# A change to a kernel

A Trainium2 kernel in raw Bass. Each change is traced through the code before it is run; then its result is given, and at the end why.

## The inputs

From the reference program:

~~~python
kernel_name = 'mk_decoder_preln_d2_seqx_r4_84fe50'
~~~

The reference program's inputs, by name, type and shape:

~~~text
x: float32 [8, 256, 512]
ctx_512: float32 [8, 256, 128]
L0_attn_Wq: float32 [512, 512]
L0_attn_bq: float32 [512]
L0_attn_Wk: float32 [512, 512]
L0_attn_bk: float32 [512]
L0_attn_Wv: float32 [512, 512]
L0_attn_bv: float32 [512]
L0_attn_Wo: float32 [512, 512]
L0_attn_bo: float32 [512]
L0_ffn_w_gate: float32 [2048, 512]
L0_ffn_w_up: float32 [2048, 512]
L0_ffn_w_down: float32 [512, 2048]
L1_attn_Wx: float32 [512, 288]
L1_attn_Wg: float32 [512, 512]
L1_attn_bg: float32 [512]
L1_attn_Wo: float32 [512, 512]
L1_attn_A: float32 [32, 128]
L1_attn_Dp: float32 [32]
L1_xattn_Wq: float32 [512, 512]
L1_xattn_Wkv_expand: float32 [1024, 128]
L1_xattn_Wout: float32 [512, 512]
L1_ffn_W: float32 [512, 512]
L1_ffn_gate_w: float32 [8, 512]
L1_ffn_A: float32 [8, 16, 512]
L1_ffn_B: float32 [8, 512, 16]
~~~

## The kernel

This version passes the check below. Parts that the changes do not touch are left out, as marked.

~~~python
from contextlib import ExitStack
import concourse.bass as bass
from concourse import mybir
F32 = mybir.dt.float32
BF16 = mybir.dt.bfloat16
F16 = mybir.dt.float16
FP8 = mybir.dt.float8e4
I32 = mybir.dt.int32
ALU = mybir.AluOpType
ACT = mybir.ActivationFunctionType
AX = mybir.AxisListType
P = 128
EPS = 1e-5
MASKED = -1e30
# ... lines 15 to 20 stand in the diff
        self.engine, self.sem, self.n = engine, sem, 0
    def __call__(self, instruction):
# ... lines 23 to 25 left out
    def wait(self, mark=None):
        self.engine.wait_ge(self.sem, self.n if mark is None else mark)
class Banks:
    def __init__(self, engine):
        self.engine, self.reader = engine, {}
# ... lines 31 to 34 left out
    def read_by(self, b, sem, value):
        self.reader[b] = (sem, value)
# ... lines 37 to 39 left out
class Split:
    def __init__(self, high, low):
        self.high, self.low = high, low
    def view(self, f):
        return Split(f(self.high), f(self.low))
def product_terms(stationary, moving):
    return ((stationary.high, moving.high), (stationary.high, moving.low), (stationary.low, moving.high))
def build(nc, x, ctx_rows, ctx_cols, A, F, M, G, Xd, out):
    B, S, D = x.shape
    DC = D // P
    TT = S // P
    L = ctx_cols.shape[1]
    PAIRS = B // 2
    H1, HD1 = 16, 32
    H2, HD2, KV2 = 32, 16, 8
    I = F["gate"].shape[0]
    FB = I // 512
    FC = I // P
    NH, N = M["Wx_delta"].shape[1] // 2, P
# ... lines 59 to 61 left out
    top = ExitStack()
    with top:
        def sb(stack, name, shape, dt=F32):
            return stack.enter_context(nc.sbuf_tensor(name, shape, dt))
        numbers = []
        def sem(name, stack=top):
            semaphore = stack.enter_context(nc.semaphore(name))
            numbers.append(semaphore.num)
            return semaphore
# ... lines 71 to 79 left out
        bank = [top.enter_context(nc.psum_tensor(f"bank{i}", [P, 512], F32)) for i in range(8)]
        bank16 = [b[:, :].bitcast(BF16) for b in bank]
        bankh = [b[:, :].bitcast(F16) for b in bank]
        def product(out, pairs, start=True, stop=True):
            terms = [t for pair in pairs for t in product_terms(*pair)]
            for i, (a_, b_) in enumerate(terms):
                last = nc.tensor.matmul(out, a_, b_, start=(start and i == 0), stop=(stop and i == len(terms) - 1))
            return last
        def split_weight(stack, name, shape):
            return Split(sb(stack, name + "_h", shape, F16), sb(stack, name + "_l", shape, F16))
        ident = sb(top, "ident", [P, P])
        ident16 = sb(top, "ident16", [P, P], BF16)
# ... lines 92 to 98 stand in the diff
        XN = [sb(top, f"XN{s}", [P, TT, D]) for s in range(2)]
        XT = [Split(sb(top, f"XH{s}", [P, DC, S], F16), sb(top, f"XL{s}", [P, DC, S], F16))
              for s in range(2)]
        stats = sb(top, "stats", [P, TT, 6])
        mv = [sb(top, f"mv{s}", [P, TT, 2]) for s in range(2)]
        var = [sb(top, f"var{s}", [P, TT]) for s in range(2)]
        rstd = [sb(top, f"rstd{s}", [P, TT]) for s in range(2)]
        QKS = [sb(top, f"QKS{s}", [P, 4 * DC * S], F16) for s in range(2)]
        QK = [Split(*(QKS[s][:, i * 2 * DC * S:(i + 1) * 2 * DC * S].rearrange("p (c a k) -> p c a k", c=DC, a=2)
# ... lines 108 to 115 stand in the diff
        done_dve, done_act, done_pool = sem("done_dve"), sem("done_act"), sem("done_pool")
        setup = sem("setup")
        with nc.Block() as block:
            @block.gpsimd
            def _(pool):
                own = Own(pool, done_pool)
                own(nc.gpsimd.memset(ident[:], 0.0))
                own(nc.gpsimd.memset(ident16[:], 0.0))
                own(nc.gpsimd.memset(identh[:], 0.0))
                own(nc.gpsimd.memset(hide_qk[:], 0.0))
# ... lines 126 to 135 stand in the diff
                for m in (ident, ident16, identh):
                    own(nc.gpsimd.affine_select(out=m[:], in_=m[:], compare_op=ALU.not_equal, fill=1.0, base=0,
                                                pattern=[[-1, P]], channel_multiplier=1))
                own(nc.gpsimd.affine_select(out=hide_qk[:], in_=hide_qk[:], compare_op=ALU.is_ge, fill=MASKED,
# ... lines 140 to 150 stand in the diff
                self.rstd_ready = sem(f"{name}_rstd_ready", st)
                self.xn_ready = sem(f"{name}_xn_ready", st)
                self.xt_ps = sem(f"{name}_xt_ps", st)
                self.xh_ready = sem(f"{name}_xh_ready", st)
                self.xt_ready = sem(f"{name}_xt_ready", st)
        def dve_norm(dve, own, n, s):
            for t in range(TT):
                own(nc.vector.bn_stats(stats[:, t, :], X[s][:, t, :]))
            own.wait()
            for t in range(TT):
                own(nc.vector.bn_aggr(mv[s][:, t, :], stats[:, t, :]))
            own.wait()
            nc.vector.tensor_scalar_add(var[s][:], mv[s][:, :, 1], EPS).then_inc(n.var_ready, 1)
            dve.wait_ge(n.rstd_ready, s + 1)
            for t in range(TT):
                nc.vector.tensor_scalar(XN[s][:, t, :], X[s][:, t, :], mv[s][:, t, 0:1], rstd[s][:, t:t + 1],
                                        ALU.subtract, ALU.mult).then_inc(n.xn_ready, 1)
        def pool_norm(pool, n, s):
            pool.wait_ge(n.var_ready, s + 1)
            nc.gpsimd.tensor_tensor(rstd[s][:], var[s][:], minus_half[:], ALU.pow).then_inc(n.rstd_ready, 1)
# ... lines 171 to 184 left out
        def dve_transposed(dve, s, xh_ready, xt_ready):
            for t in range(TT):
                dve.wait_ge(xh_ready, TT * s + t + 1)
                cols = slice(t * P, (t + 1) * P)
# ... lines 189 to 198 stand in the diff
                self.v_ps = sem(f"{name}_v_ps", st)
                self.vh_ready = sem(f"{name}_vh_ready", st)
# ... lines 201 to 209 stand in the diff
                self.pl_ready = sem(f"{name}_pl_ready", st)
                self.pv_done = sem(f"{name}_pv_done", st)
                self.o_ready = sem(f"{name}_o_ready", st)
                self.ot_ps = sem(f"{name}_ot_ps", st)
                self.oh_ready = sem(f"{name}_oh_ready", st)
                self.ot_ready = sem(f"{name}_ot_ready", st)
                self.y_ps = sem(f"{name}_y_ps", st)
                self.bias_done = sem(f"{name}_bias_done", st)
                self.x_done = sem(f"{name}_x_done", st)
            UNITS = 12
            def pe_front(self, pe, banks, s):
# ... lines 221 to 234 left out
                for t in range(TT):
# ... lines 236 to 240 left out
                    product(bank[t][:, :], [(src(k).view(lambda t_: t_[:, cols]), self.wv.view(lambda t_: t_[:, k, :]))
                                            for k in range(steps)], start=(self.bv is None)).then_inc(self.v_ps, 1)
                    banks.read_by(t, self.v_ready, TT * s + t + 1)
                pe.wait_ge(self.qk_ready, DC * s + DC)
                for u in range(self.UNITS):
                    b, j = 2 + u % 2, u % 4
                    rows = slice(32 * j, 32 * j + 32)
# ... lines 248 to 254 left out
                    else:
# ... lines 256 to 259 left out
                        last = nc.tensor.matmul(
                            bank[b][:, :].rearrange("p (c k) -> p c k", c=2)[:, :, P:S], ident16[:],
                            broadcast(hide_qk[:, :], 1, 2), start=False, stop=True)
                    last.then_inc(self.s_ps, 1)
                    banks.read_by(b, self.s_max, self.UNITS * s + u + 1)
            LAG = 3
# ... lines 266 to 291 stand in the diff
                    banks.read_by(b, self.p_ready, n + 1)
                def values(n):
                    s, h = n // H1, n % H1
# ... lines 295 to 306 left out
                def project(s):
                    for t in range(TT):
                        pe.wait_ge(self.ot_ready, TT * s + t + 1)
                        banks.take(2 + t)
                        cols = slice(t * P, (t + 1) * P)
                        product(bank[2 + t][:, :], [(XT[s].view(lambda t_: t_[:, c, cols]),
# ... lines 313 to 321 stand in the diff
                    if n == self.TURN:
                        pe_transpose(pe, banks, 0, XN, self.o_ready, lambda t: DC, self.ot_ps, self.ot_ready)
                    if n == self.TURN + 3:
                        project(0)
                for n in range(2 * H1 - self.LAG, 2 * H1):
# ... lines 327 to 329 left out
            def act_front(self, act, s):
                n = self.n
                act_transposed(act, s, n.xt_ps, n.xh_ready)
                for c in range(DC):
# ... lines 334 to 338 left out
                    else:
                        nc.scalar.activation(QK[s].high[:, c, 0, :], bank[b][:, 0:S], ACT.Identity,
                                             bias=self.bq[:, c:c + 1])
                        nc.scalar.activation(QK[s].high[:, c, 1, :], bank[b][:, S:2 * S], ACT.Identity,
                                             bias=self.bk[:, c:c + 1]).then_inc(self.qh_ready, 1)
                for t in range(TT):
                    act.wait_ge(self.v_ps, TT * s + t + 1)
# ... lines 346 to 356 stand in the diff
                    nc.scalar.activation(PR[n % 4][:, 0:S + P], bank[4 + n % 2][:, 0:S + P], ACT.Exp,
                                         scale=HD1 ** -0.5).then_inc(self.p_ready, 1)
# ... lines 359 to 361 left out
            def dve_front(self, dve, own, s):
                dve_norm(dve, own, self.n, s)
                dve_transposed(dve, s, self.n.xh_ready, self.n.xt_ready)
                for c in range(DC):
                    b = 6 + c % 2
                    dve.wait_ge(self.qh_ready, DC * s + c + 1)
                    if self.bq is None:
                        nc.vector.tensor_tensor(QK[s].low[:, c, :, :],
                                                bank[b][:, :].rearrange("p (a k) -> p a k", a=2),
                                                QK[s].high[:, c, :, :], ALU.subtract).then_inc(self.qk_ready, 1)
                    else:
                        nc.vector.scalar_tensor_tensor(QK[s].low[:, c, 0, :], bank[b][:, 0:S], self.bq[:, c:c + 1],
                                                       QK[s].high[:, c, 0, :], ALU.add, ALU.subtract)
                        nc.vector.scalar_tensor_tensor(QK[s].low[:, c, 1, :], bank[b][:, S:2 * S],
                                                       self.bk[:, c:c + 1], QK[s].high[:, c, 1, :], ALU.add,
                                                       ALU.subtract).then_inc(self.qk_ready, 1)
                for t in range(TT):
                    dve.wait_ge(self.vh_ready, TT * s + t + 1)
                    nc.vector.tensor_tensor(V1[s][:, t, :, 1, 0:HD1], bank[t][:, :].rearrange("p (h d) -> p h d", h=H1),
                                            V1[s][:, t, :, 0, 0:HD1], ALU.subtract).then_inc(self.v_ready, 1)
                for u in range(self.UNITS):
                    b, j = 2 + u % 2, u % 4
                    dve.wait_ge(self.s_ps, self.UNITS * s + u + 1)
                    heads = NM[s][:, :, 0:H1].rearrange("p t (c j) -> p t c j", j=4)
                    if u < 4:
                        nc.vector.tensor_reduce(heads[:, 0, :, j], bank[b][:, :].rearrange("p (c k) -> p c k", c=DC),
                                                AX.X, ALU.max, negate=True).then_inc(self.s_max, 1)
                    else:
                        c = 2 * ((u - 4) // 4)
# ... lines 391 to 401 stand in the diff
                    dve.wait_ge(self.pv_done, 4 * C + 4)
                    o = bank[6 + C % 2][:, 0:TT * 4 * (HD1 + 1)].rearrange("p (t j d) -> p t j d", t=TT, j=4)
# ... lines 404 to 406 left out
                    own.wait()
                    nc.vector.tensor_tensor(
                        XN[s][:, :, c * P:(c + 1) * P].rearrange("p t (j d) -> p t j d", j=4), o[:, :, :, 0:HD1],
                        broadcast(RS[:, :, 0:4], 3, HD1), ALU.mult).then_inc(self.o_ready, 1)
                def residual(s):
                    if self.bo is not None:
                        dve.wait_ge(self.bias_done, s + 1)
                    for t in range(TT):
# ... lines 415 to 420 stand in the diff
                        dve.wait_ge(self.pv_done, n - 3)
                    cols = slice(0, S + P)
                    nc.vector.tensor_tensor(PX[n % 4].low[:, cols], PR[n % 4][:, cols], PX[n % 4].high[:, cols],
                                            ALU.subtract).then_inc(self.pl_ready, 1)
# ... lines 425 to 429 left out
                        residual(0)
                normalise(2 * DC - 1)
# ... lines 432 to 443 stand in the diff
                    if n >= 4:
                        pool.wait_ge(self.pv_done, n - 3)
                    nc.gpsimd.tensor_scalar(PX[n % 4].high[:, 0:S + P], PR[n % 4][:, 0:S + P], 1.0, 0.0, ALU.mult,
                                            ALU.add).then_inc(self.ph_ready, 1)
        class Loader:
            def __init__(self, st, name, items, stage):
                self.items = items
                self.stage = stage
                self.loaded = [sem(f"{name}_loaded{i}", st) for i in range(len(stage))]
                self.high_ready = sem(f"{name}_high", st)
                self.low_ready = sem(f"{name}_low", st)
            def staged(self, i):
                dst = self.items[i][0].high
# ... lines 457 to 462 left out
            def sp(self, sp):
                for i, (_, src) in enumerate(self.items):
                    n = len(self.stage)
                    if i >= n:
                        sp.wait_ge(self.low_ready, i - n + 1)
                    sp.dma_start(self.staged(i), src).then_inc(self.loaded[i % n], 16)
            def act(self, act):
                for i, (w, _) in enumerate(self.items):
                    n = len(self.stage)
                    act.wait_ge(self.loaded[i % n], 16 * (i // n + 1))
                    nc.scalar.copy(w.high, self.staged(i)).then_inc(self.high_ready, 1)
            def dve(self, dve):
                for i, (w, _) in enumerate(self.items):
                    dve.wait_ge(self.high_ready, i + 1)
                    nc.vector.tensor_tensor(w.low, self.staged(i), w.high, ALU.subtract).then_inc(self.low_ready, 1)
        def whole(w):
            return w.view(lambda t_: t_[:, :, :] if len(t_.shape) == 3 else t_[:, :])
        l0 = ExitStack()
        with l0:
            wq, wk, wv, wo = (split_weight(l0, f"l0_{n}", [P, DC, D]) for n in ("wq", "wk", "wv", "wo"))
            bq, bk = (sb(l0, f"l0_{n}", [P, DC]) for n in ("bq", "bk"))
            bv, bo = split_weight(l0, "l0_bv", [P, D]), sb(l0, "l0_bo", [P, D])
# ... lines 485 to 489 left out
            with quant:
# ... lines 491 to 512 left out
                with nc.Block() as block:
                    @block.sync
                    def _(sp):
                        loader.sp(sp)
                        for i, (src, _, _) in enumerate(units):
                            if i >= 2:
                                sp.wait_ge(raw_free, i - 1)
                            dst = raw[i % 2][:, :].rearrange("p (a k) -> p a k", a=src.shape[1])
                            sp.dma_start(dst, src).then_inc(raw_in[i % 2], 16)
                    @block.scalar
                    def _(act):
# ... lines 524 to 527 left out
                        for i, (_, name, g) in enumerate(units):
                            for half in range(2):
                                act.wait_ge(w_ps, 2 * i + half + 1)
                                src = bank16[(2 * i + half) % 4]
                                if name == "down":
                                    dst = down16[:, 8 * half:8 * half + 8, g * P:(g + 1) * P]
                                    src = src.rearrange("p (k n) -> p k n", k=8)
                                else:
                                    w = gate16 if name == "gate" else up16
                                    dst = w[:, 2 * half:2 * half + 2, g * 512:(g + 1) * 512]
# ... lines 538 to 559 left out
                    def _(dve):
                        own = Own(dve, done_dve)
                        loader.dve(dve)
                        for i in range(U):
# ... lines 564 to 568 left out
                            own.wait()
                            own(nc.vector.tensor_scalar(q_max[:], q_max[:], TINY, HUGE, ALU.max, ALU.min))
                            own.wait()
                            own(nc.vector.tensor_scalar(q_e[:].bitcast(I32), q_max[:].bitcast(I32), EXPONENT, None,
                                                        ALU.bitwise_and))
                            own.wait()
# ... lines 575 to 577 left out
                            own.wait()
                            nc.vector.tensor_tensor(blocks(qy), blocks(src), broadcast(q_inv[:], 2, BLOCK),
                                                    ALU.mult).then_inc(raw_free, 1)
# ... lines 581 to 583 left out
                            own.wait()
                            own(nc.vector.tensor_scalar(qc[:], qc[:], 1.0, ALIGN / 2, ALU.max, ALU.mult))
                            own.wait()
                            own(nc.vector.tensor_tensor(qy[:], qy[:], qc[:], ALU.add))
                            own.wait()
                            own(nc.vector.tensor_tensor(qy[:], qy[:], qc[:], ALU.subtract))
                            own.wait()
                            own(nc.vector.tensor_scalar(qy[:], qy[:], 6.0, -6.0, ALU.min, ALU.max))
                            own.wait()
                            if i >= 2:
                                dve.wait_ge(w_ps, 2 * (i - 1))
                            nc.vector.tensor_tensor(blocks(w16[i % 2]), blocks(qy), broadcast(q_sc[:], 2, BLOCK),
                                                    ALU.mult).then_inc(w16_ready, 1)
                            dve.wait_ge(w16_ready, i + 1)
                        own.wait()
                        dve.sem_clear(done_dve)
            clear(numbers[before:])
# ... lines 601 to 619 stand in the diff
                def _(pool):
                    for s in range(2):
                        nc.gpsimd.memset(V2[s][:], 0.0).then_inc(prep, 1)
                    nc.gpsimd.memset(low_rows[:], 0.0).then_inc(prep, 1)
                    pool.wait_ge(prep, 3)
                    for s in range(2):
                        nc.gpsimd.memset(V2[s][:, :, :, 0, HD2:HD2 + 1], 1.0).then_inc(prep, 1)
                    for i, r in enumerate((32, 96)):
# ... lines 628 to 635 stand in the diff
                x_in="SP: X", ctx_in="SP: KR", val_in="SP: V2", krh_ready="", ks_ready="", xs_ready="DVE: XS",
                qs_ps="PE: 8 of 32 transposed", qs_ready="ACT: they are in QS", vh_ready="", v_ready="", ph_ready="", pl_ready="", s_ps="PE: scores [query, key] of a pair of heads",
                s_max="DVE: their maxima", nm_ready="", nm_ps="", nmt_ready="", st_ps="", p_ready="", pv_done="",
                o_ready="DVE: a chunk of 8 heads normalised", x_done="Pool: X updated")
            c2s = {n: sem(f"xattn_{n}", l0) for n in names}
            fs = {n: sem(f"ffn_{n}", l0) for n in (
                "xq_ready", "xqt_ps", "xqt_ready", "gu_ps", "silu_ready", "in_done", "iq_ready", "iqt_ps",
                "iqt_ready", "down_ps", "x_done")}
            stored = sem("l0_stored", l0)
            loop_sems = numbers[first:]
            def quantise(dve, own, src, nb, dst):
# ... lines 647 to 650 left out
                own.wait()
                own(nc.vector.tensor_scalar(m, m, TINY, HUGE, ALU.max, ALU.min))
                own.wait()
                own(nc.vector.tensor_scalar(e.bitcast(I32), m.bitcast(I32), EXPONENT, None, ALU.bitwise_and))
                own.wait()
# ... lines 656 to 658 left out
                own.wait()
                own(nc.vector.tensor_tensor(blocks(Z8[:, 0:n]), blocks(src), broadcast(inv, 2, BLOCK), ALU.mult,
                                            saturate=False))
                own.wait()
                own(nc.vector.tensor_scalar(Z16[:, 0:n], Z8[:, 0:n], 7.5 / 64, -7.5 / 64, ALU.min, ALU.max))
                own.wait()
                return nc.vector.tensor_tensor(blocks(dst), blocks(Z16[:, 0:n]), broadcast(sc, 2, BLOCK), ALU.mult)
            with nc.Fori(0, PAIRS) as it:
                with nc.Block() as block:
                    @block.sync
                    def _(sp):
                        for s in range(2):
                            n = 2 * it + s
                            sp.dma_start(X[s][:, :, :], x[bass.ds(n, 1)].rearrange("a (t p) d -> p (a t) d", p=P)
                                         ).then_inc(c2s["x_in"], 16)
                            sp.wait_ge(c2s["x_in"], 16 * (s + 1))
                            for t in range(TT):
# ... lines 676 to 681 stand in the diff
                                sp.wait_ge(c2s["ks_ready"], s)
                            for u in range(P // HD2):
                                sp.dma_start(KR[HD2 * u:HD2 * (u + 1), :, :],
                                             ctx_cols[bass.ds(n, 1)].rearrange("a (g d) k -> (a d) g k", d=HD2)
                                             ).then_inc(c2s["ctx_in"], 16)
                        for s in range(2):
                            n = 2 * it + s
                            sp.wait_ge(fs["x_done"], TT * s + TT)
                            sp.dma_start(Xd[bass.ds(n, 1)].rearrange("a (t p) d -> p (a t) d", p=P), X[s][:, :, :]
                                         ).then_inc(stored, 16)
                        sp.wait_ge(stored, 32)
                    @block.tensor
                    def _(pe):
# ... lines 695 to 698 left out
                        def x_front(s):
# ... lines 700 to 712 left out
                            for u in range(32):
                                t, g, i, b = u // 16, (u % 16) // 2, u % 2, 2 + u % 2
                                rows = slice(64 * i, 64 * i + 64)
# ... lines 716 to 732 left out
                        def x_scores(n):
                            s, h, b = n // H2, n % H2, 4 + n % 2
                            g, pair, i = h // 4, h // 2, h % 2
                            rows = slice(64 * i, 64 * i + 64)
# ... lines 737 to 877 left out
                    def _(dve):
# ... lines 879 to 883 left out
                        for s in range(2):
# ... lines 885 to 896 left out
                            part = lambda t, i: XS[:, t, :, :].rearrange("p h (a r d) -> p h a r d", a=2, r=2)[
# ... lines 898 to 951 left out
                        def product(T):
                            for fb in range(FB):
                                g = T * FB + fb
                                dve.wait_ge(fs["silu_ready"], g + 1)
                                if fb == 0:
                                    own.wait()
                                nc.vector.tensor_tensor(IN[T % 2][:, fb * 512:(fb + 1) * 512], SG[g % 2][:, :],
                                                        bank[4 + g % 2][:, :], ALU.mult).then_inc(fs["in_done"], 1)
                            dve.wait_ge(fs["in_done"], (T + 1) * FB)
                            if T:
                                dve.wait_ge(fs["iqt_ps"], 2 * T)
                            else:
                                dve.wait_ge(fs["xqt_ps"], 2 * TT)
                                dve.wait_ge(fs["xq_ready"], 2)
                            quantise(dve, own, IN[T % 2][:, :], I // BLOCK, IQ[T % 2][:, :]
                                     ).then_inc(fs["iq_ready"], 1)
                            dve.wait_ge(fs["iq_ready"], T + 1)
# ... lines 969 to 978 left out
                        own.wait()
                        dve.sem_clear(done_dve)
                    @block.gpsimd
# ... lines 982 to 987 stand in the diff
                        def add_mixed(s):
# ... lines 989 to 1003 left out
        l1 = ExitStack()
        with l1:
# ... lines 1006 to 1012 left out
            xq_w = split_weight(l1, "xq_w", [P, DC, D])
            xkv_w = split_weight(l1, "xkv_w", [P, 2, D])
            xo_w = split_weight(l1, "xo_w", [P, DC, D])
# ... lines 1016 to 1021 left out
            BT = [split_weight(l1, f"BT{s}", [P, S]) for s in range(2)]
            CS = [sb(l1, f"CS{s}", [P, S]) for s in range(2)]
            db = [sb(l1, f"db{s}", [2 * NH, S], F16) for s in range(2)]
            pickh = sb(l1, "pickh", [2 * NH, NH, P], F16)
# ... lines 1026 to 1032 stand in the diff
            GT = [sb(l1, f"GT{s}", [P, TT, D]) for s in range(2)]
            LG = sb(l1, "LG", [P, TT, E])
            m1, m2 = sb(l1, "m1", [P, TT]), sb(l1, "m2", [P, TT])
            t1, t2, pick1, pick2, ex = (sb(l1, n, [P, TT, E]) for n in ("t1", "t2", "pick1", "pick2", "ex"))
# ... lines 1037 to 1042 left out
            with prep1:
# ... lines 1044 to 1050 left out
              with nc.Block() as block:
                @block.sync
                def _(sp):
                    loader.sp(sp)
                    sp.wait_ge(loader.low_ready, len(loader.items))
                @block.scalar
                def _(act):
                    pairs = [(A_T[:, :], M["A"]), (g_b[:, :], M["bg"].partition_broadcast(P)),
                             (d_p[:, :], M["Dp"].partition_broadcast(P))]
                    for dst, src in pairs:
                        act.dma_start(dst, src).then_inc(w1_in, 16)
# ... lines 1062 to 1064 left out
                def _(pool):
                    nc.gpsimd.memset(pickh[:], 0.0).then_inc(pickh_made, 1)
                    for fold in range(2):
                        pool.wait_ge(pickh_made, fold + 1)
                        nc.gpsimd.affine_select(out=pickh[:], in_=pickh[:], compare_op=ALU.not_equal, fill=1.0,
                                                base=-NH * fold, pattern=[[-1, NH], [0, P]],
                                                channel_multiplier=1).then_inc(pickh_made, 1)
                @block.vector
                def _(dve):
# ... lines 1074 to 1077 left out
                    for i in range(2):
                        nc.vector.memset(DA[i][:, :, 0:1], 0.0).then_inc(done_dve, 1)
# ... lines 1080 to 1083 left out
            x_in, ctx_in = sem("l1_x_in", l1), sem("l1_ctx_in", l1)
            nm_ = Norm(l1, "ssm")
            ms = {n: sem(f"ssm_{n}", l1) for n in (
                "bc_ps", "bc_ready", "b_low_ready", "db_ps", "dbh_ready", "db_ready", "gate_ps", "gate_z", "gate_ready",
                "z_ps", "w_ready", "e_ready", "l_ready", "delta_ready", "da_ready", "dd_ready", "hs_ready",
# ... lines 1089 to 1096 stand in the diff
            stored = sem("l1_stored", l1)
            loop_sems = numbers[first:]
            with nc.Fori(0, PAIRS) as it:
                with nc.Block() as block:
                    @block.sync
                    def _(sp):
                        for s in range(2):
                            n = 2 * it + s
                            sp.dma_start(X[s][:, :, :], Xd[bass.ds(n, 1)].rearrange("a (t p) d -> p (a t) d", p=P)
                                         ).then_inc(x_in, 16)
                            sp.wait_ge(x_in, 16 * (s + 1))
                            if s:
# ... lines 1109 to 1114 stand in the diff
                            sp.dma_start(out[bass.ds(n, 1)].rearrange("a (t p) d -> p (a t) d", p=P), X[s][:, :, :]
                                         ).then_inc(stored, 16)
                        sp.wait_ge(stored, 32)
# ... lines 1118 to 1284 left out
                    def _(dve):
# ... lines 1286 to 1419 left out
                        own.wait()
                        dve.sem_clear(done_dve)
                    @block.gpsimd
                    def _(pool):
                        for s in range(2):
                            pool_norm(pool, nm_, s)
                        for s in range(2):
                            pool.wait_ge(nm_.xt_ps, TT * s + TT)
                            nc.gpsimd.tensor_tensor(
# ... lines 1429 to 1431 left out
                                ALU.mult).then_inc(ms["skip_ready"], 1)
                        def square(G):
                            pool.wait_ge(ms["delta_ready"], G + 1)
                            if G >= 2:
                                pool.wait_ge(ms["hs_ready"], G - 1)
                            nc.gpsimd.tensor_tensor(DD[G % 2][:, :, :], Zs[G % 3][:, :, :], Zs[G % 3][:, :, :],
                                                    ALU.mult).then_inc(ms["dd_ready"], 1)
                        def times_c(G):
                            heads = HS[G % 2][:, HG // 2:HG, :]
                            pool.wait_ge(ms["hs_ready"], G + 1)
# ... lines 1442 to 1444 left out
                        for G in range(2 * NG):
                            if G >= 1:
                                times_c(G - 1)
                            if G + 1 < 2 * NG:
                                square(G + 1)
# ... lines 1450 to 1455 stand in the diff
                clear(loop_sems)
def kernel(**inputs):
# ... lines 1458 to 1467 left out
    B, S, D = w["x"].shape
# ... lines 1469 to 1474 left out
    F = {n: dram(f"f_{n}", w[f"L0_ffn_w_{n}"]) for n in ("gate", "up", "down")}
# ... lines 1476 to 1489 left out
~~~

## The check

Each version is built for the chip and then run in the instruction-level simulator with its race detector on. The run must end, and the outputs must be finite and agree with the reference within bounds. A version can fail by a data race, a semaphore race, a deadlock, NaN or inf, wrong values, a read of memory that it has not written, or a refusal by the build. The simulator fills memory that was never written with NaN and refuses most reads of bytes that still belong to an earlier tile.

## Change 1, to the kernel above

~~~diff
--- before.py
+++ after.py
@@ -15,6 +15,7 @@
 EXPONENT = 0x7F800000
 BLOCK = 32
 TINY, HUGE = 2.0 ** -100, 2.0 ** 120
+RANGE = 256.0
 ALIGN = 1.5 * 2.0 ** 23
 class Own:
     def __init__(self, engine, sem):
@@ -92,7 +93,6 @@
         identh = sb(top, "identh", [P, P], F16)
         hide_qk = sb(top, "hide_qk", [P, P], BF16)
         hide_kq = sb(top, "hide_kq", [P, P], BF16)
-        pick = sb(top, "pick", [P, 32, P], BF16)
         minus_half = sb(top, "minus_half", [P, TT])
         ones = sb(top, "ones", [P, 1])
         X = [sb(top, f"X{s}", [P, TT, D]) for s in range(2)]
@@ -108,8 +108,8 @@
                       for i in range(2))) for s in range(2)]
         V1 = [sb(top, f"V1{s}", [P, TT, H1, 2, HD1 + 1], F16) for s in range(2)]
         NM = [sb(top, f"NM{s}", [P, TT, 32]) for s in range(2)]
-        NMH = [sb(top, f"NMH{s}", [P, TT, 4, 32], BF16) for s in range(2)]
-        NMT = [sb(top, f"NMT{s}", [P, S], BF16) for s in range(2)]
+        NQ = [Split(sb(top, f"NQH{s}", [32, S], F16), sb(top, f"NQL{s}", [32, S], F16))
+              for s in range(2)]
         PR = [sb(top, f"PR{i}", [P, 512]) for i in range(4)]
         PX = [Split(sb(top, f"PH{i}", [P, 512], F16), sb(top, f"PL{i}", [P, 512], F16)) for i in range(4)]
         RS = sb(top, "RS", [P, TT, 8])
@@ -126,10 +126,9 @@
                 own(nc.gpsimd.memset(hide_kq[:], 0.0))
                 own(nc.gpsimd.memset(minus_half[:], -0.5))
                 own(nc.gpsimd.memset(ones[:], 1.0))
-                own(nc.gpsimd.memset(pick[:], 0.0))
                 for s in range(2):
                     own(nc.gpsimd.memset(V1[s][:], 0.0))
-                    own(nc.gpsimd.memset(NMH[s][:], 0.0))
+                    own(nc.gpsimd.memset(NM[s][:], 0.0))
                 own.wait()
                 for s in range(2):
                     own(nc.gpsimd.memset(V1[s][:, :, :, 0, HD1:HD1 + 1], 1.0))
@@ -140,11 +139,7 @@
                                             base=0, pattern=[[-1, P]], channel_multiplier=1))
                 own(nc.gpsimd.affine_select(out=hide_kq[:], in_=hide_kq[:], compare_op=ALU.is_ge, fill=MASKED,
                                             base=0, pattern=[[1, P]], channel_multiplier=-1))
-                for third in range(4):
-                    own(nc.gpsimd.affine_select(out=pick[:], in_=pick[:], compare_op=ALU.not_equal, fill=1.0,
-                                                base=-32 * third, pattern=[[-1, 32], [0, P]],
-                                                channel_multiplier=1))
-                    own.wait()
+                own.wait()
         class Norm:
             def __init__(self, st, name):
                 self.var_ready = sem(f"{name}_var_ready", st)
@@ -189,10 +184,15 @@
                 nc.vector.tensor_tensor(XT[s].low[:, :, cols], bank[t][:, :].rearrange("p (c k) -> p c k", c=DC),
                                         XT[s].high[:, :, cols], ALU.subtract).then_inc(xt_ready, 1)
         class Causal:
-            def __init__(self, st, name, wq, wk, wv, wo, bq=None, bk=None, bv=None, bo=None, cross=False):
+            def __init__(self, st, name, stack, wq, wk, wv, wo, bq=None, bk=None, bv=None, bo=None, cross=False,
+                         free=None):
                 self.n = Norm(st, name)
                 self.wq, self.wk, self.wv, self.wo = wq, wk, wv, wo
                 self.bq, self.bk, self.bv, self.bo, self.cross = bq, bk, bv, bo, cross
+                self.stack, self.free = stack, free
+                self.stack_in = [sem(f"{name}_stack_in{s}", st) for s in range(2)]
+                self.max_in = [sem(f"{name}_max_in{s}", st) for s in range(2)]
+                self.rest_ready = sem(f"{name}_rest_ready", st)
                 self.qk_ps = sem(f"{name}_qk_ps", st)
                 self.qh_ready = sem(f"{name}_qh_ready", st)
                 self.qk_ready = sem(f"{name}_qk_ready", st)
@@ -201,9 +201,9 @@
                 self.v_ready = sem(f"{name}_v_ready", st)
                 self.s_ps = sem(f"{name}_s_ps", st)
                 self.s_max = sem(f"{name}_s_max", st)
-                self.nm_ready = sem(f"{name}_nm_ready", st)
                 self.nm_ps = sem(f"{name}_nm_ps", st)
-                self.nmt_ready = sem(f"{name}_nmt_ready", st)
+                self.nqh_ready = sem(f"{name}_nqh_ready", st)
+                self.nq_ready = sem(f"{name}_nq_ready", st)
                 self.st_ps = sem(f"{name}_st_ps", st)
                 self.p_ready = sem(f"{name}_p_ready", st)
                 self.ph_ready = sem(f"{name}_ph_ready", st)
@@ -266,26 +266,23 @@
             TURN = H1 + 5
             def pe_back(self, pe, banks):
                 def maxima(s):
-                    pe.wait_ge(self.nm_ready, s + 1)
+                    pe.wait_ge(self.s_max, self.UNITS * (s + 1))
                     banks.take(s)
                     for t in range(TT):
-                        last = nc.tensor.transpose(bank16[s][:, t * P:(t + 1) * P],
-                                                   NMH[s][:, t, :, :].rearrange("p a h -> p (a h)"), ident16[:])
+                        last = nc.tensor.transpose(bank[s][0:32, t * P:(t + 1) * P], NM[s][:, t, :], ident[:])
                     last.then_inc(self.nm_ps, 1)
-                    banks.read_by(s, self.nmt_ready, s + 1)
-                    pe.wait_ge(self.nmt_ready, s + 1)
-                    pe.wait_ge(self.v_ready, TT * s + TT)
+                    banks.read_by(s, self.nq_ready, s + 1)
                 def scores(n):
                     s, h, b = n // H1, n % H1, 4 + n % 2
-                    c, j = h // 4, h % 4
-                    rows = slice(32 * j, 32 * j + 32)
+                    if h == 0:
+                        pe.wait_ge(self.stack_in[s], 16 * 24)
+                        pe.wait_ge(self.max_in[s], 16 * 2)
+                        pe.wait_ge(self.rest_ready, 2 * s + 2)
+                        pe.wait_ge(self.v_ready, TT * s + TT)
                     banks.take(b)
-                    q, k = (QK[s].view(lambda t_: t_[rows, c, i, :]) for i in range(2))
-                    product(bank[b][:, 0:S], [(k.view(lambda t_: t_[:, 0:P]), q)], stop=False)
-                    product(bank[b][:, S:S + P], [(k.view(lambda t_: t_[:, P:S]), q.view(lambda t_: t_[:, P:S]))],
-                            start=False, stop=False)
-                    nc.tensor.matmul(bank[b][:, 0:S], pick[:, h, :], NMT[s][:, :], start=False, stop=False)
-                    nc.tensor.matmul(bank[b][:, S:S + P], pick[:, h, :], NMT[s][:, P:S], start=False, stop=False)
+                    q, k = self.stack[s][:, 0, h, :], self.stack[s][:, 1, h, :]
+                    nc.tensor.matmul(bank[b][:, 0:S], k[:, 0:P], q, start=True, stop=False)
+                    nc.tensor.matmul(bank[b][:, S:S + P], k[:, P:S], q[:, P:S], start=False, stop=False)
                     diagonal = bank[b][:, :].rearrange("p (a k) -> p a k", a=2)[:, :, 0:P]
                     nc.tensor.matmul(diagonal, ident16[:], broadcast(hide_kq[:, :], 1, 2), start=False,
                                      stop=True).then_inc(self.st_ps, 1)
@@ -313,9 +310,9 @@
                                                      self.wo.view(lambda t_: t_[:, c, :])) for c in range(DC)]
                                 ).then_inc(self.y_ps, 1)
                         banks.read_by(2 + t, self.x_done, TT * s + t + 1)
+                for s in range(2):
+                    maxima(s)
                 for n in range(2 * H1):
-                    if n % H1 == 0:
-                        maxima(n // H1)
                     scores(n)
                     if n >= self.LAG:
                         values(n - self.LAG)
@@ -346,11 +343,10 @@
                     nc.scalar.copy(V1[s][:, t, :, 0, 0:HD1], bank[t][:, :].rearrange("p (h d) -> p h d", h=H1)
                                    ).then_inc(self.vh_ready, 1)
             def act_back(self, act):
+                for s in range(2):
+                    act.wait_ge(self.nm_ps, s + 1)
+                    nc.scalar.mul(NQ[s].high[:, :], bank[s][0:32, 0:S], 1 / RANGE).then_inc(self.nqh_ready, 1)
                 for n in range(2 * H1):
-                    s, h = n // H1, n % H1
-                    if h == 0:
-                        act.wait_ge(self.nm_ps, s + 1)
-                        nc.scalar.copy(NMT[s][:, :], bank16[s][:, 0:S]).then_inc(self.nmt_ready, 1)
                     act.wait_ge(self.st_ps, n + 1)
                     if n >= 4:
                         act.wait_ge(self.pl_ready, n - 3)
@@ -391,11 +387,6 @@
                         nc.vector.tensor_reduce(heads[:, 1, c:c + 2, j],
                                                 bank[b][:, :].rearrange("p (c k) -> p c k", c=2),
                                                 AX.X, ALU.max, negate=True).then_inc(self.s_max, 1)
-                dve.wait_ge(self.s_max, self.UNITS * s + self.UNITS)
-                own(nc.vector.tensor_copy(NMH[s][:, :, 0, 0:H1], NM[s][:, :, 0:H1]))
-                own.wait()
-                nc.vector.tensor_tensor(NMH[s][:, :, 1, 0:H1], NM[s][:, :, 0:H1], NMH[s][:, :, 0, 0:H1],
-                                        ALU.subtract).then_inc(self.nm_ready, 1)
             def dve_back(self, dve, own):
                 def normalise(C):
                     s, c = C // DC, C % DC
@@ -415,6 +406,10 @@
                         dve.wait_ge(self.y_ps, TT * s + t + 1)
                         nc.vector.tensor_tensor(X[s][:, t, :], X[s][:, t, :], bank[2 + t][:, :],
                                                 ALU.add).then_inc(self.x_done, 1)
+                for s in range(2):
+                    dve.wait_ge(self.nqh_ready, s + 1)
+                    nc.vector.scalar_tensor_tensor(NQ[s].low[:, :], bank[s][0:32, 0:S], 1 / RANGE, NQ[s].high[:, :],
+                                                   ALU.mult, ALU.subtract).then_inc(self.nq_ready, 1)
                 for n in range(2 * H1):
                     dve.wait_ge(self.ph_ready, n + 1)
                     if n >= 4:
@@ -432,12 +427,37 @@
                 dve_transposed(dve, 1, self.oh_ready, self.ot_ready)
                 residual(1)
                 dve.wait_ge(self.x_done, 2 * TT)
+            def sp_stack(self, sp, s):
+                sp.wait_ge(self.qk_ready, DC * s + DC)
+                if self.free is not None:
+                    sp.wait_ge(*self.free)
+                high, low = (part[:, :, :, :].rearrange("p c a k -> p a c k") for part in (QK[s].high, QK[s].low))
+                for j in range(4):
+                    rows = slice(32 * j, 32 * j + 32)
+                    dst = self.stack[s].rearrange("p a (c j) k -> p a c j k", j=4)[:, :, :, j, :]
+                    for slot, q, k in ((0, high, high), (1, low, high), (2, high, low)):
+                        to = slice(32 * slot, 32 * slot + 32)
+                        sp.dma_start(dst[to, 0], q[rows, 0]).then_inc(self.stack_in[s], 16)
+                        sp.dma_start(dst[to, 1], k[rows, 1]).then_inc(self.stack_in[s], 16)
+            def sp_maxima(self, sp, s):
+                sp.wait_ge(self.nq_ready, s + 1)
+                sp.wait_ge(self.rest_ready, 2 * s + 1)
+                for i, part in enumerate((NQ[s].high, NQ[s].low)):
+                    sp.dma_start(self.stack[s][96 + i:97 + i, 0, :, :], part[0:H1, :]).then_inc(self.max_in[s], 16)
             def pool_part(self, pool, s):
                 pool_norm(pool, self.n, s)
                 if self.bo is not None:
                     pool.wait_ge(self.n.xn_ready, TT * s + TT)
                     nc.gpsimd.tensor_tensor(X[s][:, :, :], X[s][:, :, :], broadcast(self.bo[:, :], 1, TT),
                                             ALU.add).then_inc(self.bias_done, 1)
+            def pool_stack(self, pool):
+                pool.wait_ge(*((self.bias_done, 2) if self.bo is not None else (self.n.rstd_ready, 2)))
+                if self.free is not None:
+                    pool.wait_ge(*self.free)
+                for s in range(2):
+                    for i, value in enumerate((0.0, RANGE)):
+                        nc.gpsimd.memset(self.stack[s][96:P, i, :, :], value).then_inc(self.rest_ready, 1)
+                        pool.wait_ge(self.rest_ready, 2 * s + i + 1)
             def pool_back(self, pool):
                 for n in range(2 * H1):
                     pool.wait_ge(self.p_ready, n + 1)
@@ -601,19 +621,24 @@
             work = sb(l0, "work", [P, 4096])
             XS = work[:, 0:2048].bitcast(F16).rearrange("p (t h r) -> p t h r", t=TT, h=H2)
             QS = [QKS[s][:, :].rearrange("p (h k) -> p h k", k=S) for s in range(2)]
-            KR = work[:, 2048:4096].rearrange("p (g k) -> p g k", g=KV2)
-            KRH = sb(l0, "KRH", [P, KV2, S], F16)
+            stack0 = sb(l0, "stack0", [P, 4096])
+            stacks = [w_[:, :].bitcast(F16).rearrange("p (a h k) -> p a h k", a=2, h=H1) for w_ in (stack0, work)]
+            KR = stack0[:, 0:2048].rearrange("p (g k) -> p g k", g=KV2)
+            KRH = stack0[:, 2048:3072].bitcast(F16).rearrange("p (g k) -> p g k", g=KV2)
             KS = [sb(l0, f"KS{s}", [P, KV2, S], F16) for s in range(2)]
             low_rows = sb(l0, "low_rows", [P, 1])
             VR = [sb(l0, f"VR{s}", [P, TT, KV2, HD2]) for s in range(2)]
             V2 = [sb(l0, f"V2{s}", [P, TT, KV2, 2, HD2 + 1], F16) for s in range(2)]
-            SG = [sb(l0, f"SG{i}", [P, 512]) for i in range(2)]
+            SG = [stack0[:, 3072 + 512 * i:3584 + 512 * i] for i in range(2)]
             IN = [work[:, 0:I]] * 2
             IQ = [work[:, I:I + I // 2].bitcast(BF16)] * 2
             IQT = [work[:, I + I // 2:2 * I].bitcast(BF16).rearrange("p (f n) -> p f n", f=FC)] * 2
-            Z8 = sb(l0, "Z8", [P, I], FP8)
-            Z16 = sb(l0, "Z16", [P, I], BF16)
+            Z8 = stack0[:, 0:I // 4].bitcast(FP8)
+            Z16 = stack0[:, 512:512 + I // 2].bitcast(BF16)
             a_max, a_e, a_inv, a_sc = (sb(l0, n, [P, I // BLOCK]) for n in ("a_max", "a_e", "a_inv", "a_sc"))
+            pick = sb(l0, "pick", [P, 32, P], BF16)
+            NMH = [sb(l0, f"NMH{s}", [P, TT, 4, 32], BF16) for s in range(2)]
+            NMT = [sb(l0, f"NMT{s}", [P, S], BF16) for s in range(2)]
             prep = sem("prep", l0)
             with nc.Block() as block:
                 @block.gpsimd
@@ -628,8 +653,17 @@
                         pool.wait_ge(prep, 5 + i)
                         nc.gpsimd.memset(low_rows[r:r + 32, :], -1.0).then_inc(prep, 1)
                     pool.wait_ge(prep, 7)
+                    nc.gpsimd.memset(pick[:], 0.0).then_inc(prep, 1)
+                    for s in range(2):
+                        nc.gpsimd.memset(NMH[s][:], 0.0).then_inc(prep, 1)
+                    pool.wait_ge(prep, 10)
+                    for i in range(4):
+                        nc.gpsimd.affine_select(out=pick[:], in_=pick[:], compare_op=ALU.not_equal, fill=1.0,
+                                                base=-32 * i, pattern=[[-1, 32], [0, P]],
+                                                channel_multiplier=1).then_inc(prep, 1)
+                        pool.wait_ge(prep, 11 + i)
             first = len(numbers)
-            a = Causal(l0, "attn", wq, wk, wv, wo, bq, bk, bv, bo)
+            a = Causal(l0, "attn", stacks, wq, wk, wv, wo, bq, bk, bv, bo)
             c2 = Norm(l0, "xattn")
             nf = Norm(l0, "ffn")
             names = dict(
@@ -676,6 +710,11 @@
                                 sp.dma_start(VR[s][:, t, :, :],
                                              ctx_rows[bass.ds(n, 1), t * P:(t + 1) * P, :].rearrange(
                                                  "a p (g d) -> (a p) g d", g=KV2)).then_inc(c2s["val_in"], 16)
+                        for s in range(2):
+                            a.sp_stack(sp, s)
+                        for s in range(2):
+                            a.sp_maxima(sp, s)
+                        sp.wait_ge(a.st_ps, H1)
                         for s in range(2):
                             n = 2 * it + s
                             if s:
@@ -982,6 +1021,7 @@
                     def _(pool):
                         for s in range(2):
                             a.pool_part(pool, s)
+                        a.pool_stack(pool)
                         a.pool_back(pool)
                         for s in range(2):
                             pool_norm(pool, c2, s)
@@ -1026,7 +1066,7 @@
             HG, NG = 4, NH // 4
             chunks = sb(l1, "chunks", [P, 10, HG, S])
             Zs, Ws = [chunks[:, i] for i in range(3)], [chunks[:, 3 + i] for i in range(3)]
-            DA, DD = [chunks[:, 6 + i] for i in range(2)], [chunks[:, 8 + i] for i in range(2)]
+            DD, DA = [chunks[:, 6 + i] for i in range(2)], [chunks[:, 8 + i] for i in range(2)]
             staging = [chunks[:, i:i + 2].rearrange("p a h t -> p (a h t)") for i in range(0, 10, 2)]
             HS = [sb(l1, f"HS{i}", [P, HG, S]) for i in range(2)]
             CR = HS[0][:, 0, :]
@@ -1089,8 +1129,10 @@
                 "hc_ready", "hc_pool_ready", "y_mm", "skip_ready", "sum_ready", "mix_ready", "mh_ready", "mt_ps",
                 "mt_ready", "y_ps", "x_done")}
             ch_ready, ct_ready = sem("l1_ch_ready", l1), sem("l1_ct_ready", l1)
-            c = Causal(l1, "cross", xq_w, xkv_w.view(lambda t_: t_[:, 0:1, :]), xkv_w.view(lambda t_: t_[:, 1:2, :]),
-                       xo_w, cross=True)
+            stacks = [chunks[:, 4 * i:4 * i + 4].rearrange("p a h t -> p (a h t)").bitcast(F16).rearrange(
+                "p (a h k) -> p a h k", a=2, h=H1) for i in range(2)]
+            c = Causal(l1, "cross", stacks, xq_w, xkv_w.view(lambda t_: t_[:, 0:1, :]), xkv_w.view(lambda t_: t_[:, 1:2, :]),
+                       xo_w, cross=True, free=(ms["hs_ready"], 2 * NG))
             nl = Norm(l1, "lora")
             ls = {n: sem(f"lora_{n}", l1) for n in (
                 "ag_ps", "lg_ready", "ex_shift", "ex_ready", "hw_ready", "hwt_ps", "hwh_ready", "hwt_ready", "y_ps", "x_done")}
@@ -1109,6 +1151,10 @@
                                 sp.wait_ge(ct_ready, s)
                             sp.dma_start(CR, ctx_cols[bass.ds(n, 1)].rearrange("a d k -> (a d) k")
                                          ).then_inc(ctx_in, 16)
+                        for s in range(2):
+                            c.sp_stack(sp, s)
+                        for s in range(2):
+                            c.sp_maxima(sp, s)
                         for s in range(2):
                             n = 2 * it + s
                             sp.wait_ge(ls["x_done"], TT * s + TT)
@@ -1450,6 +1496,7 @@
                         times_c(2 * NG - 1)
                         for s in range(2):
                             c.pool_part(pool, s)
+                        c.pool_stack(pool)
                         c.pool_back(pool)
                         for s in range(2):
                             pool_norm(pool, nl, s)
~~~

### Trace

1. Hunks in order.
- `RANGE = 256.0` is added.
- `pick` leaves the top stack. `NMH`/`NMT` leave it too. `NQ` (high and low, [32,S] F16, two samples) arrives.
- The setup block zeroes `NM` in place of `NMH` and drops the `pick` selects.
- `Causal` takes `stack` and `free`, and gains semaphores `stack_in`, `max_in`, `rest_ready`, `nqh_ready`, `nq_ready`. It loses `nm_ready` and `nmt_ready`.
- `maxima` transposes fp32 `NM` into banks 0 and 1. `scores` becomes two 128-row matmuls plus the mask.
- ACT and DVE write `NQ` before their back loops.
- `sp_stack`, `sp_maxima` and `pool_stack` are new.
- l0: `stack0` is new, `work` is the second stack. `KR`, `KRH`, `SG`, `Z8`, `Z16` alias `stack0`. `pick`, `NMH`, `NMT` are made there.
- l0 SP waits `a.st_ps` for H1 before the `KR` loads.
- l1: `DD` and `DA` swap chunks, the stacks are chunks 0–3 and 4–7, and `free` is `hs_ready` at 2*NG.

2. Arithmetic of the stack. The slots are (q high, k high), (q low, k high), (q high, k low) in rows 0–31, 32–63, 64–95, the same three products as `product_terms`. Rows 96 and 97 of side 0 hold -max/256 high and low. Rows 98–127 of side 0 are 0, and side 1 rows 96–127 are 256. The sum adds (high+low)*256 = -max per query, and the idle rows add 0*256. The result is [key, query], as before. fp16 granularity of the low part near 6e-8, times 256, is about 1.5e-5, and the same bias enters every key of a query, so it cancels in the normalisation.

3. Head indexing. `H1*HD1` = 512 gives DC = 4. `dst` splits 16 heads as (c j), so head h = 4c+j, matching the former `c, j = h // 4, h % 4`. `q[rows, 0]` is [32,4,256] and `dst[to, 0]` is [32,4,256]. Partitions come from dim 0 only on both sides. Each stack holds 2*16*256 = 8192 fp16, which is 4096 fp32 words.

4. DMA counts. There are 4 values of j, 3 slots and 2 DMAs each: 24, and PE waits `16 * 24`. The maxima use 2 DMAs, waited as 32. Each wait asks for the full total on a semaphore of its own per sample, so the Trainium skill's warning in DMA: Bandwidth & Descriptors about partial increments of overlapping DMAs does not bite.

5. Are the rows in the `sp_maxima` DMA legal? The destination is [1,16,256] in partition 96+i, the source [16,256] over 16 partitions. Both have 4096 elements in the order h, k, and no later dim crosses partitions. Whether the builder accepts ranks 3 and 2 is not shown by any printed line. This stays a small unknown.

6. Pool against SP on rows 96–127. `pool_stack` gives `rest_ready` 1, 2 for s=0 and 3, 4 for s=1. SP waits 1 and 3, after the zero of side 0. PE waits 2 and 4. The maxima therefore land on the zeros and are not overwritten. `sp_stack` touches rows 0–95 only.

7. Maxima path. DVE makes 12 increments of `s_max` per sample; PE waits 12, then 24. Heads 16–31 of `NM` come from the setup memset at first, later from finite l0 cross values. Transposing [128,32] with `ident` [128,128] gives [32,128] fp32, legal in PSUM. The second transpose clears bits but not data. ACT waits `nm_ps` and reads rows 0:32, all written. DVE waits `nqh_ready`, with one PSUM input, then raises `nq_ready`. Before `maxima(1)`, `banks.take(1)` covers the last `v_ready`. ACT on bank 1 beside DVE on bank 0 is no collision, and within one bank the order is by semaphore.

8. Is there a cycle? `scores(0)` needs `max_in[0]`, which needs SP past `sp_stack(1)`, hence `qk_ready` 8, from both fronts. The back methods loop over both samples, and DVE writes `NQ` at the start of `dve_back`. PE issues both `maxima` before any `scores`, so ACT passes both `nm_ps` waits. Pool's `bias_done` and `rstd_ready` waits come from its own earlier instructions. No cycle appears here. At n=16 the waits are `stack_in[1]`, `max_in[1]`, `rest_ready` 4 and `v_ready` 4, all reached.

9. Matmul flags. The first matmul starts with columns 0:256. The second has start=False and overwrites 256:384 where bits were just cleared. The mask adds on 0:128 and 256:384. `st_ps` sits on the last matmul, and matmuls complete in order (TensorE: Matmul & The Clock Gate), so `st_ps` = 16 means `stack0` has been read completely.

10. `KR` in `stack0`. SP waits `st_ps` ≥ 16 before the DMA into columns 0:2048, so the write after read is ordered. Could a reader of `KR` precede the back loops and hang? DVE lines before its sample loop and the ACT and PE bodies are left out. The Pool body printed runs `pool_back` before `c2`. The placement cannot be settled and stays a residual risk.

11. Other aliases: `KR` 0:2048, `KRH` 2048:3072, `SG` 3072:3584 and 3584:4096, all disjoint. `Z8` 0:512 and `Z16` 512:1536 with I = 2048 are FFN buffers, used after cross attention has consumed `KR`. `XS` in `work` needs `X` from the self-attention residual, which follows every score. The attention stack in `work` is filled before that, and nothing else in the iteration uses `work` earlier.

12. l0 space, in bytes. Top: 24576 (X, XN, XT) + 16384 (QKS) + 8448 (V1) + 16384 (PR, PX) + 512 (NM) + 2048 (NQ) + 1536 (identities, masks) + 188 = 70076. l0: 32768 weights + 4128 biases + 49152 FFN weights + 32768 (work, stack0) + 8192 KS + 2048 VR + 2176 V2 + 1024 + 4 + 8192 pick + 2048 (NMH, NMT) = 142500. The sum is 212576 against about 208 KiB. Rounding small tensors to 32 bytes adds about 250, still inside. Growth is 4 KiB. An allocation on an unseen line could break this, but every buffer of the l0 loop named by the printed code is counted.

13. l0 prep counts: 7 before, then 8, 9, 10 for `pick` and two `NMH`, wait 10, then 11 to 14 waited one by one. `pick` and `NMH` are ready before the loop.

14. l1. Stacks cover chunks 0–7, and `DA` is now 8 and 9, so its zero column, set once in the prep block, survives each pair. `free` waits the last `hs_ready`. `square` writes `DD` guarded by `hs_ready`, so DD's reader precedes it, and `Zs`, `Ws` feed the scan. Pool's own reads precede its memset through that chain. `times_c` uses `HS`, outside `chunks`. `ms` exists before `Causal` is built. The remaining readers of `Zs` and `Ws` are left out.

15. Reset. The new semaphores of `a` are created after `first`, so `loop_sems` holds them. Every DMA increment of these new semaphores is waited by PE within the block.

16. Forecast. No certain fault was found. The riskiest new access is the `KR` load into `stack0`, closed by `sp.wait_ge(a.st_ps, H1)`. Remaining doubts are the narrow space margin, the rank of the maxima DMA, and the unseen place of the `KR` readers. A pass is expected.

Verdict before the run: it passes the check (chance of passing: 76 in 100).

### Result

The version passed the check.

## Why change 1 passed

A near version failed with a semaphore race:

~~~text
SemaphoreRace: PE (I-1346) waits for semaphore $122 attn_stack_in >= 384, which can be met by SP (I-860) (incremented it to 16), SP (I-861) (incremented it to 32), SP (I-862) (incremented it to 48), SP (I-863) (incremented it to 64), SP (I-864) (incremented it to 80), SP (I-865) (incremented it to 96), SP (I-866) (incremented it to 112), SP (I-867) (incremented it to 128), SP (I-868) (incremented it to 144), SP (I-869) (incremented it to 160), SP (I-870) (incremented it to 176), SP (I-871) (incremented it to 192), SP (I-872) (incremented it to 208), SP (I-873) (incremented it to 224), SP (I-874) (incremented it to 240), SP (I-875) (incremented it to 256), SP (I-876) (incremented it to 272),  [cut]
~~~

From that version to this one:

~~~diff
--- before.py
+++ after.py
@@ -191,6 +191,6 @@
                 self.bq, self.bk, self.bv, self.bo, self.cross = bq, bk, bv, bo, cross
                 self.stack, self.free = stack, free
-                self.stack_in = sem(f"{name}_stack_in", st)
-                self.max_in = sem(f"{name}_max_in", st)
+                self.stack_in = [sem(f"{name}_stack_in{s}", st) for s in range(2)]
+                self.max_in = [sem(f"{name}_max_in{s}", st) for s in range(2)]
                 self.rest_ready = sem(f"{name}_rest_ready", st)
                 self.qk_ps = sem(f"{name}_qk_ps", st)
@@ -276,6 +276,6 @@
                     s, h, b = n // H1, n % H1, 4 + n % 2
                     if h == 0:
-                        pe.wait_ge(self.stack_in, 16 * 24 * (s + 1))
-                        pe.wait_ge(self.max_in, 16 * 2 * (s + 1))
+                        pe.wait_ge(self.stack_in[s], 16 * 24)
+                        pe.wait_ge(self.max_in[s], 16 * 2)
                         pe.wait_ge(self.rest_ready, 2 * s + 2)
                         pe.wait_ge(self.v_ready, TT * s + TT)
@@ -438,11 +438,11 @@
                     for slot, q, k in ((0, high, high), (1, low, high), (2, high, low)):
                         to = slice(32 * slot, 32 * slot + 32)
-                        sp.dma_start(dst[to, 0], q[rows, 0]).then_inc(self.stack_in, 16)
-                        sp.dma_start(dst[to, 1], k[rows, 1]).then_inc(self.stack_in, 16)
+                        sp.dma_start(dst[to, 0], q[rows, 0]).then_inc(self.stack_in[s], 16)
+                        sp.dma_start(dst[to, 1], k[rows, 1]).then_inc(self.stack_in[s], 16)
             def sp_maxima(self, sp, s):
                 sp.wait_ge(self.nq_ready, s + 1)
                 sp.wait_ge(self.rest_ready, 2 * s + 1)
                 for i, part in enumerate((NQ[s].high, NQ[s].low)):
-                    sp.dma_start(self.stack[s][96 + i:97 + i, 0, :, :], part[0:H1, :]).then_inc(self.max_in, 16)
+                    sp.dma_start(self.stack[s][96 + i:97 + i, 0, :, :], part[0:H1, :]).then_inc(self.max_in[s], 16)
             def pool_part(self, pool, s):
                 pool_norm(pool, self.n, s)
~~~

The most fragile place is the handoff from the SP DMAs to PE. `sp_stack(sp, 0)` issues 24 DMAs (4 values of j, 3 slots, 2 each). `sp_stack(sp, 1)` then waits for `qk_ready` (and for `free` in the cross layer, since `attn` passes none), but never for the first 24 to land, so both samples' DMAs can be in flight together.

The passing code creates `self.stack_in` as one semaphore per sample, and PE waits `16 * 24` = 384 on `self.stack_in[s]`. That is everything the semaphore receives in a pair, so 384 means all 24 landed.

The near version used one semaphore, with `16 * 24 * (s + 1)`. Its total is 768, so PE's wait for 384 could be met partly by sample 1's increments while a sample 0 DMA was outstanding. The message names that wait, PE I-1346 on `attn_stack_in >= 384`, and lists SP increments from I-860. Its list is cut before any sample 1 DMA, so the exact mix is likely, not shown.

The rule is in the message's kind and in the skill page on DMA: DMAs in flight that share a semaphore can fill each other's count. `max_in` had the same shape (2 DMAs per sample, 32 then 64) and was split too; the visible message does not name it.

The reuse of `stack0` for `KR` is held by `sp.wait_ge(a.st_ps, H1)`: sample 0's 16 scores finish first.

On a chip. No chip run of this version is shown, and a pass in the simulator leaves that open.

The trace in hindsight. The forecast was right. Step 4 decided it: it counted 24 and 2 DMAs, and saw that each wait asks for the full total of a semaphore kept per sample, which is just what the near version lacked. Step 16 nevertheless ranked the `KR` load as the riskiest access.

One reason in step 11 is false, though its conclusion holds. The residual does not follow every score: `project(0)` runs at n = `TURN + 3` = 24, so `residual(0)` can come before sample 1's last scores, which read `work`. What protects `work` is that `dve_back` ends with `residual(1)` and its `x_done` wait, as long as DVE writes `XS` after it (the calls are on left-out lines). The byte sum of step 12 recounts to 212576 against about 208 KiB, though the allocations of the FFN weights are on left-out lines.

The pass settles step 5's doubt about the ranks of the maxima DMA, step 10's about the place of the `KR` readers, and step 12's about space, for the build and the simulator only. Steps 10, 11 and 14 rested partly on left-out lines.

To carry over. When batches of DMAs for two samples are issued and nothing orders the second batch's increments after the first's or after the wait for the first batch, check that each batch has its own semaphore or that the wait asks for the semaphore's whole outstanding total; a cumulative threshold for the first batch can be met by the second.
